# Conditioned projection, then quantized ternary-weight feed-forward with a residual

A Trainium2 kernel in raw Bass, and a series of changes to it. Each change is traced through the code, then its result is given.

The kernel turns each 128 by 256 slice of `x` on the Tensor engine, forms `(n * v + v_sum) * q_emb` on Vector and Scalar, and multiplies by `cw2` two slices at a time. Vector finds each row's quantization step, and GpSimd rounds activations and weights to integers by adding a large base. Per slice, `h_product`, a tanh-form gelu on Scalar, a second quantization and `o_product` follow in a pipeline with four `g` slots and two output banks, peeled at both ends around a `Fori` loop on each compute engine. PSUM is one tensor of eight banks that successive stages reuse, and every transfer between engines is ordered by a hand-written semaphore count. Vector adds the scaled product into `x_sb`, and SP stores the slices to `out`.

## The reference

~~~python
import numpy as np
import jax
import jax.numpy as jnp
def _softmax(x, axis=-1):
    return jax.nn.softmax(x, axis=axis)
def _gelu(x):
    return jax.nn.gelu(x, approximate=True)
def _silu(x):
    return jax.nn.silu(x)
def _sigmoid(x):
    return jax.nn.sigmoid(x)
def _layernorm(x, axis=-1, eps=1e-05):
    m = jnp.mean(x, axis=axis, keepdims=True)
    v = jnp.var(x, axis=axis, keepdims=True)
    return (x - m) / jnp.sqrt(v + eps)
def _scatter_add(tgt, idx, src, axis=0):
    return tgt.at[idx].add(src)
def _segment_sum(src, seg, n):
    return jax.ops.segment_sum(src, seg, n)
kernel_name = 'mk_adaln_ffn_d1_seqx_r8_f84b39'
def setup_inputs(seed: int=0):
    np.random.seed(seed)
    _w = jnp.asarray
    def _rec_inputs():
        import jax
        import jax.numpy as jnp
        _rk = jax.random.key(seed)
        x = -8.015e-05 + 0.9999 * jax.random.normal(jax.random.fold_in(_rk, 1), (16, 128, 256), jnp.float32)
        _lenS = 128 - jax.random.randint(jax.random.fold_in(_rk, 7), (16,), 0, max(1, 128 // 4) + 1, jnp.int32)
        _lenS2 = 128 - jax.random.randint(jax.random.fold_in(_rk, 8), (16,), 0, max(1, 128 // 4) + 1, jnp.int32)
        cond_1024 = 0.00191187 + 0.999416 * jax.random.normal(jax.random.fold_in(_rk, 11), (16, 128), jnp.float32)
        return (x, cond_1024)
    x, cond_1024 = _rec_inputs()
    def _L0_cond_setup():
        import jax, jax.numpy as jnp
        import numpy as np
        B, N, V_DIM, Q_DIM = (32, 100, 256, 128)
        key = jax.random.key(seed)
        k1, k2, k3, k4 = jax.random.split(key, 4)
        v = jax.random.normal(k1, (B, N, V_DIM), dtype=jnp.float32)
        q = jax.random.normal(k2, (B, Q_DIM), dtype=jnp.float32)
        W3 = jax.random.normal(k3, (Q_DIM, V_DIM), dtype=jnp.float32) * (1.0 / np.sqrt(Q_DIM))
        b3 = jnp.zeros((V_DIM,), dtype=jnp.float32)
        W2 = jax.random.normal(k4, (V_DIM, V_DIM), dtype=jnp.float32) * (1.0 / np.sqrt(V_DIM))
        b2 = jnp.zeros((V_DIM,), dtype=jnp.float32)
        return {'v': v, 'q': q, 'W3': W3, 'b3': b3, 'W2': W2, 'b2': b2}
    _L0_cond_all = _L0_cond_setup()
    _L0_cond_in = {k: v for k, v in _L0_cond_all.items() if k in ('W3', 'b3', 'W2', 'b2')}
    del _L0_cond_all
    def _L0_ffn_setup():
        import jax, jax.numpy as jnp
        import numpy as np
        EPS = 1e-05
        def _act_quant(x):
            scale = 127.0 / jnp.clip(jnp.max(jnp.abs(x), axis=-1, keepdims=True), EPS)
            return jnp.clip(jnp.round(x * scale), -128.0, 127.0) / scale
        def _weight_quant(w):
            scale = 1.0 / jnp.clip(jnp.mean(jnp.abs(w)), EPS)
            return jnp.clip(jnp.round(w * scale), -1.0, 1.0) / scale
        def _bitlinear(x, w):
            xq = x + jax.lax.stop_gradient(_act_quant(x) - x)
            wq = w + jax.lax.stop_gradient(_weight_quant(w) - w)
            return jnp.einsum('bsd,hd->bsh', xq, wq)
        key = jax.random.key(seed)
        k1, k2, k3 = jax.random.split(key, 3)
        B, S, D, H = (4, 512, 256, 1024)
        x = jax.random.normal(k1, (B, S, D), dtype=jnp.float32)
        w1 = jax.random.normal(k2, (H, D), dtype=jnp.float32) * (1.0 / np.sqrt(D))
        w2 = jax.random.normal(k3, (D, H), dtype=jnp.float32) * (1.0 / np.sqrt(H))
        return {'x': x, 'w1': w1, 'w2': w2}
    _L0_ffn_all = _L0_ffn_setup()
    _L0_ffn_in = {k: v for k, v in _L0_ffn_all.items() if k in ('w1', 'w2')}
    del _L0_ffn_all
    return {'x': x, 'cond_1024': cond_1024, 'L0_cond_W3': _L0_cond_in['W3'], 'L0_cond_b3': _L0_cond_in['b3'], 'L0_cond_W2': _L0_cond_in['W2'], 'L0_cond_b2': _L0_cond_in['b2'], 'L0_ffn_w1': _L0_ffn_in['w1'], 'L0_ffn_w2': _L0_ffn_in['w2']}
def reference(x, cond_1024, L0_cond_W3, L0_cond_b3, L0_cond_W2, L0_cond_b2, L0_ffn_w1, L0_ffn_w2):
    import jax
    import jax.numpy as jnp
    def _L0_cond_ref(v, q, W3, b3, W2, b2):
        import jax, jax.numpy as jnp
        import numpy as np
        B, N, V_DIM, Q_DIM = (32, 100, 256, 128)
        q_emb = jax.nn.relu(q @ W3 + b3)
        n = v.shape[1]
        v_sum = jnp.sum(v, axis=1, keepdims=True)
        x = (n * v + v_sum) * q_emb[:, None, :]
        return jax.nn.relu(x @ W2 + b2)
    def _L0_ffn_ref(x, w1, w2):
        import jax, jax.numpy as jnp
        import numpy as np
        EPS = 1e-05
        def _act_quant(x):
            scale = 127.0 / jnp.clip(jnp.max(jnp.abs(x), axis=-1, keepdims=True), EPS)
            return jnp.clip(jnp.round(x * scale), -128.0, 127.0) / scale
        def _weight_quant(w):
            scale = 1.0 / jnp.clip(jnp.mean(jnp.abs(w)), EPS)
            return jnp.clip(jnp.round(w * scale), -1.0, 1.0) / scale
        def _bitlinear(x, w):
            xq = x + jax.lax.stop_gradient(_act_quant(x) - x)
            wq = w + jax.lax.stop_gradient(_weight_quant(w) - w)
            return jnp.einsum('bsd,hd->bsh', xq, wq)
        h = _bitlinear(x, w1)
        h = jax.nn.gelu(h)
        return _bitlinear(h, w2)
    x = x + _L0_ffn_ref(_L0_cond_ref(x, cond_1024, L0_cond_W3, L0_cond_b3, L0_cond_W2, L0_cond_b2), L0_ffn_w1, L0_ffn_w2)
    return x
_drawn_inputs = setup_inputs
def setup_inputs(seed=0):
    import zlib
    import numpy as np
    out = dict(_drawn_inputs(seed))
    spreads = {'L0_cond_b3': (0.0, 0.1), 'L0_cond_b2': (0.0, 0.1)}
    factors = {}
    for name, (base, spread) in spreads.items():
        noise = np.random.default_rng([zlib.crc32(name.encode()), seed]).standard_normal(out[name].shape)
        drawn = base * np.exp(spread * noise) if base else spread * noise
        out[name] = jnp.asarray(drawn.astype(out[name].dtype))
    for name, factor in factors.items():
        out[name] = (out[name] * factor).astype(out[name].dtype)
    return out
~~~

## The kernel

This version passes the check below.

~~~python
import concourse.bass as bass
from concourse import mybir
from contextlib import ExitStack
def adaln_bit_ffn_kernel(
    nc: bass.Bass,
    x: bass.AP,
    cond: bass.AP,
    cond_w3: bass.AP,
    cond_b3: bass.AP,
    cond_w2: bass.AP,
    cond_b2: bass.AP,
    ffn_w1: bass.AP,
    ffn_w2: bass.AP,
    out: bass.AP,
):
    fp32 = mybir.dt.float32
    bf16 = mybir.dt.bfloat16
    fp16 = mybir.dt.float16
    ALU = mybir.AluOpType
    ACT = mybir.ActivationFunctionType
    AX = mybir.AxisListType
    B, N, D = x.shape
    Q = cond.shape[1]
    H = ffn_w1.shape[0]
    P = 128
    C = D // P
    K = H // P
    KH = K // 2
    HH = H // 2
    W = H * D
    EPS = 1e-5
    QMAX = 127.0
    Y_BASE = 128.0
    G_BASE = 1536.0
    W_BASE = 1.5 * 2.0 ** 23
    H_BANK = 512
    U = 2
    PAIRS = B // U
    Y_LAG, YT_LAG = 2, 4
    XT_SLOTS = 3
    G_LAG, O_LAG = 3, 4
    G_SLOTS, O_SLOTS = 4, 2
    B_PEEL = 4
    LAST = (B - 1) % G_SLOTS
    WARM_UP = 8
    X_LOADS = [(0, 2), (2, 4), (4, 6), (6, 8), (8, 12), (12, B)]
    ctx = ExitStack()
    with ctx:
        def sb(name, shape, dt):
            return ctx.enter_context(nc.sbuf_tensor(name, shape, dt))
        def sem(name):
            return ctx.enter_context(nc.semaphore(name))
        x_sb = sb("x_sb", [P, B, D], fp32)
        cond_sb = sb("cond_sb", [B + C, Q], fp32)
        condT = sb("condT", [Q, B + C], fp32)
        cw3 = sb("cw3", [Q, D], fp32)
        cw2 = sb("cw2", [P, C, D], fp32)
        cb2 = sb("cb2", [P, D], fp32)
        w1_f = sb("w1_f", [P, K * D], fp32)
        w2_f = sb("w2_f", [P, C * H], fp32)
        w1_q = sb("w1_q", [P, K, D], bf16)
        w2_q = sb("w2_q", [P, C, H], bf16)
        w1T = sb("w1T", [P, C, H], bf16)
        w2T = sb("w2T", [P, K, D], bf16)
        abs_scratch = sb("abs_scratch", [P, 2, K * D], fp32)
        ident = sb("ident", [P, P], fp32)
        ident_bf = sb("ident_bf", [P, P], bf16)
        ident_h = sb("ident_h", [P, P], fp16)
        ones = sb("ones", [P, P], fp32)
        minus_base = sb("minus_base", [P, 1], fp32)
        q = sb("q", [P, B, C], fp32)
        n_q = sb("n_q", [P, B, C], fp32)
        x_sum = sb("x_sum", [P, 2, U, C], fp32)
        x_sum_q = sb("x_sum_q", [P, 2, U, C], fp32)
        w_rows = sb("w_rows", [P, 2], fp32)
        w_mean = sb("w_mean", [P, 2], fp32)
        w_neg = sb("w_neg", [P, 2], fp32)
        w_inv = sb("w_inv", [P, 2], fp32)
        xxT = sb("xxT", [P, XT_SLOTS, U, C, N], fp32)
        y = sb("y", [P, 2, U, D], fp32)
        y_max = sb("y_max", [P, 2, U], fp32)
        y_step = sb("y_step", [P, B], fp32)
        y_inv = sb("y_inv", [P, 2, U], fp32)
        yq = sb("yq", [P, 2, U, D], bf16)
        yqT = sb("yqT", [P, C, B * N], bf16)
        h_scale = sb("h_scale", [P, B], fp32)
        g = sb("g", [P, G_SLOTS, H], fp32)
        g_max = sb("g_max", [P, G_SLOTS], fp32)
        g_step = sb("g_step", [P, G_SLOTS], fp32)
        g_inv = sb("g_inv", [P, G_SLOTS], fp32)
        o_scale = sb("o_scale", [P, B], fp32)
        gq = sb("gq", [P, G_SLOTS, H], fp16)
        half_max = sb("half_max", [P, 2], fp32)
        gqT = sb("gqT", [P, G_SLOTS, K, N], bf16)
        banks = ctx.enter_context(nc.psum_tensor("banks", [P, 8, H_BANK], fp32))
        xT_ps = [banks[:, s, :].rearrange("p (u c n) -> p u c n", u=U, c=C) for s in (0, 1)]
        y_ps = [banks[:, s, :].rearrange("p (u d) -> p u d", u=U) for s in (2, 3)]
        yqT_ps = [banks[:, s, 0:U * D // 2].bitcast(bf16) for s in (4, 5)]
        w1T_ps = [banks[:, s, :].bitcast(bf16) for s in (6, 7)]
        w2T_ps = [banks[:, s, :].bitcast(bf16) for s in (2, 3)]
        small_ps = banks[:, 7, :]
        h_ps = [banks[:, 6:8, :], banks[:, 0:2, :]]
        gT_ps = [banks[:, s, :].bitcast(fp16) for s in (4, 5)]
        o_ps = [banks[:, s, 0:D] for s in (2, 3)]
        x_in = [sem(f"x_in{n}") for n in range(len(X_LOADS))]
        cond_in, cw3_in, cw2_in, cb2_in = (sem(n) for n in ("cond_in", "cw3_in", "cw2_in", "cb2_in"))
        w1_in, w2_in, stored = sem("w1_in"), sem("w2_in"), sem("stored")
        zeroed, ident_ok, ident16_ok, ones_ok = (sem(n) for n in ("zeroed", "ident_ok", "ident16_ok", "ones_ok"))
        condT_ps_ok, condT_ok, q_ps_ok, q_ok, n_q_ok = (
            sem(n) for n in ("condT_ps_ok", "condT_ok", "q_ps_ok", "q_ok", "n_q_ok"))
        w_rows_ok = [sem("w1_rows_ok"), sem("w2_rows_ok")]
        w_total_ok, w_mean_ok, w_inv_ok, w_clip_ok, w_based_ok = (
            sem(n) for n in ("w_total_ok", "w_mean_ok", "w_inv_ok", "w_clip_ok", "w_based_ok"))
        w_q_ok, wT_ps_ok, wT_act, wT_dve = (sem(n) for n in ("w_q_ok", "wT_ps_ok", "wT_act", "wT_dve"))
        xT_ps_ok, x_sum_ok, x_sum_q_ok, xxT_ok = (sem(n) for n in ("xT_ps_ok", "x_sum_ok", "x_sum_q_ok", "xxT_ok"))
        y_ps_ok, y_ok = sem("y_ps_ok"), sem("y_ok")
        y_step_ok, y_inv_ok, yq_ok, yqT_ps_ok, yqT_ok, h_scale_ok = (
            sem(n) for n in ("y_step_ok", "y_inv_ok", "yq_ok", "yqT_ps_ok", "yqT_ok", "h_scale_ok"))
        h_ok, g_ok, g_max_ok, g_step_ok, g_inv_ok, gq_ok = (
            sem(n) for n in ("h_ok", "g_ok", "g_max_ok", "g_step_ok", "g_inv_ok", "gq_ok"))
        gT_ps_ok, gqT_ok = sem("gT_ps_ok"), sem("gqT_ok")
        h_half_ok, g_half_ok, half_max_ok, gq_half_ok, gT_half_ok, gqT_half_ok = (
            sem(n) for n in ("h_half_ok", "g_half_ok", "half_max_ok", "gq_half_ok", "gT_half_ok", "gqT_half_ok"))
        o_scale_ok, o_ps_ok, o_ok = sem("o_scale_ok"), sem("o_ps_ok"), sem("o_ok")
        waited = sem("waited")
        block = ctx.enter_context(nc.Block())
        def wait_apart(eng, s, value):
            eng.wait_ge(s, value)
            eng.sem_inc(waited, 1)
        def early(t, n):
            return isinstance(t, int) and t < n
        @block.sync
        def _(sp):
            def load_x(n):
                a, b = X_LOADS[n]
                sp.dma_start(x_sb[:, a:b, :], x[a:b].rearrange("b n d -> n b d")).then_inc(x_in[n], 16)
            load_x(0)
            sp.dma_start(cw3[:, :], cond_w3).then_inc(cw3_in, 16)
            load_x(1)
            load_x(2)
            load_x(3)
            sp.dma_start(w1_f[:, :].rearrange("p (k d) -> p k d", k=K),
                         ffn_w1.rearrange("(k p) d -> p k d", p=P)).then_inc(w1_in, 16)
            load_x(4)
            sp.dma_start(w2_f[:, :].rearrange("p (c h) -> p c h", c=C),
                         ffn_w2.rearrange("(c p) h -> p c h", p=P)).then_inc(w2_in, 16)
            load_x(5)
            with sp.Fori(0, B) as t:
                sp.wait_ge(o_ok, O_SLOTS + t + 1)
                sp.dma_start(out[bass.ds(t, 1)].rearrange("b n d -> n b d"),
                             x_sb[:, bass.ds(t, 1), :]).then_inc(stored, 16)
            sp.wait_ge(stored, 16 * B)
        @block.gpsimd
        def _(pool):
            nc.gpsimd.memset(ident[:, :], 0.0).then_inc(zeroed, 1)
            pool.wait_ge(zeroed, 1)
            nc.gpsimd.affine_select(out=ident[:, :], in_=ident[:, :], compare_op=ALU.not_equal, fill=1.0,
                                    base=0, pattern=[[-1, P]], channel_multiplier=1).then_inc(ident_ok, 1)
            def y_integers(p):
                pool.wait_ge(y_inv_ok, p + 1)
                if p >= 2:
                    pool.wait_ge(yqT_ps_ok, p - 1)
                for u in range(U):
                    last = nc.gpsimd.tensor_scalar(yq[:, p % 2, u, :], y[:, p % 2, u, :], y_inv[:, p % 2, u:u + 1],
                                                   Y_BASE, ALU.mult, ALU.add)
                last.then_inc(yq_ok, 1)
            def w_based(n, w_f):
                pool.wait_ge(w_clip_ok, n + 1)
                nc.gpsimd.tensor_scalar(w_f[:, :], w_f[:, :], w_inv[:, n:n + 1], W_BASE,
                                        ALU.mult, ALU.add).then_inc(w_based_ok, 1)
            def w_integers(n, w_f, w_q):
                pool.wait_ge(w_based_ok, n + 1)
                nc.gpsimd.tensor_scalar(w_q, w_f[:, :], -W_BASE, 1.0, ALU.add, ALU.mult).then_inc(w_q_ok, 1)
            def g_integers(t, s):
                pool.wait_ge(g_inv_ok, t + 1)
                if not early(t, G_SLOTS):
                    wait_apart(pool, gT_ps_ok, t + 1 - G_SLOTS)
                nc.gpsimd.tensor_scalar(gq[:, s, :], g[:, s, :], g_inv[:, s:s + 1], G_BASE,
                                        ALU.mult, ALU.add).then_inc(gq_ok, 1)
            y_integers(0)
            y_integers(1)
            w_based(0, w1_f)
            y_integers(2)
            w_integers(0, w1_f, w1_q[:, :, :].rearrange("p k d -> p (k d)"))
            y_integers(3)
            w_based(1, w2_f)
            y_integers(4)
            w_integers(1, w2_f, w2_q[:, :, :].rearrange("p c h -> p (c h)"))
            y_integers(5)
            y_integers(6)
            g_integers(0, 0)
            y_integers(7)
            for t in range(1, B_PEEL):
                g_integers(t, t)
            with pool.Fori(B_PEEL, B - B_PEEL - 3, G_SLOTS) as i:
                for u in range(G_SLOTS):
                    g_integers(i + u, u)
            for t in range(B - B_PEEL, B - 1):
                g_integers(t, t % G_SLOTS)
            pool.wait_ge(g_inv_ok, B)
            pool.wait_ge(gT_ps_ok, B - G_SLOTS)
            nc.gpsimd.tensor_scalar(gq[:, LAST, HH:H], g[:, LAST, HH:H], g_inv[:, LAST:LAST + 1], G_BASE,
                                    ALU.mult, ALU.add).then_inc(gq_ok, 1)
        @block.scalar
        def _(act):
            act.dma_start(cond_sb[0:B, :], cond).then_inc(cond_in, 16)
            act.dma_start(cond_sb[B:B + C, :], cond_b3.rearrange("(c d) -> c d", c=C)).then_inc(cond_in, 16)
            act.dma_start(cw2[:, :, :], cond_w2.rearrange("(c p) e -> p c e", p=P)).then_inc(cw2_in, 16)
            act.dma_start(cb2[:, :], cond_b2.rearrange("(o e) -> o e", o=1).broadcast_to([P, D])).then_inc(cb2_in, 16)
            nc.scalar.preload_act_table(ACT.Gelu_apprx_tanh)
            def scaled_x(p):
                act.wait_ge(x_sum_q_ok, p + 1)
                if p == 0:
                    act.wait_ge(n_q_ok, 1)
                if p >= XT_SLOTS:
                    act.wait_ge(y_ps_ok, p + 1 - XT_SLOTS)
                for u in range(U):
                    for c in range(C):
                        last = nc.scalar.activation(xxT[:, p % XT_SLOTS, u, c, :], xT_ps[p % 2][:, u, c, :], ACT.Identity,
                                                    scale=n_q[:, U * p + u, c:c + 1], bias=x_sum_q[:, p % 2, u, c:c + 1])
                    last.then_inc(xxT_ok, 1)
            def turned_y(p):
                act.wait_ge(yqT_ps_ok, p + 1)
                nc.scalar.activation(
                    yqT[:, :, U * p * N:U * (p + 1) * N].rearrange("p c (u n) -> p u c n", u=U),
                    yqT_ps[p % 2].rearrange("p (u c n) -> p u c n", u=U, c=C),
                    ACT.Relu, bias=minus_base[:, :]).then_inc(yqT_ok, 1)
            def w_abs(n, w_f, w_in):
                act.wait_ge(w_in, 16)
                nc.scalar.activation(abs_scratch[:, n, :], w_f[:, :], ACT.Abs,
                                     accum_out=w_rows[:, n:n + 1]).then_inc(w_rows_ok[n], 1)
            def w_turned(n, wT_part, wT_ps):
                act.wait_ge(wT_ps_ok, n + 1)
                nc.scalar.copy(wT_part, wT_ps[0]).then_inc(wT_act, 1)
            for j in range(PAIRS):
                if j == 3:
                    w_abs(0, w1_f, w1_in)
                if j == PAIRS - 1:
                    w_turned(0, w1T[:, 0, :], w1T_ps)
                scaled_x(j)
                if j == 4:
                    w_abs(1, w2_f, w2_in)
                if j >= YT_LAG:
                    turned_y(j - YT_LAG)
            def gelu(t, s):
                act.wait_ge(h_ok, t + 1)
                if not early(t, G_SLOTS):
                    act.wait_ge(gq_ok, t + 1 - G_SLOTS)
                nc.scalar.activation(g[:, s, :], h_ps[s % 2].rearrange("p b n -> p (b n)"), ACT.Gelu_apprx_tanh,
                                     scale=h_scale[:, bass.ds(t, 1)]).then_inc(g_ok, 1)
            def turned_g(t, s):
                act.wait_ge(gT_ps_ok, t + 1)
                nc.scalar.activation(gqT[:, s, :, :].rearrange("p k n -> p (k n)"), gT_ps[s % 2], ACT.Copy,
                                     bias=-G_BASE).then_inc(gqT_ok, 1)
            act.wait_ge(h_scale_ok, 1)
            gelu(0, 0)
            turned_y(PAIRS - 4)
            gelu(1, 1)
            turned_y(PAIRS - 3)
            turned_y(PAIRS - 2)
            gelu(2, 2)
            w_turned(1, w2T[:, 0:KH, :].rearrange("p k d -> p (k d)"), w2T_ps)
            turned_y(PAIRS - 1)
            turned_g(0, 0)
            gelu(3, 3)
            act.wait_ge(h_scale_ok, 2)
            with act.Fori(B_PEEL, B - B_PEEL - 3, G_SLOTS) as i:
                for u in range(G_SLOTS):
                    turned_g(i + u - G_LAG, (u - G_LAG) % G_SLOTS)
                    gelu(i + u, u)
            for i in range(B - B_PEEL, B - 1):
                turned_g(i - G_LAG, (i - G_LAG) % G_SLOTS)
                gelu(i, i % G_SLOTS)
            turned_g(B - 1 - G_LAG, (B - 1 - G_LAG) % G_SLOTS)
            act.wait_ge(h_half_ok, 1)
            act.wait_ge(gq_ok, B - G_SLOTS)
            nc.scalar.activation(g[:, LAST, 0:HH], h_ps[LAST % 2][:, 0, :], ACT.Gelu_apprx_tanh,
                                 scale=h_scale[:, B - 1:B]).then_inc(g_half_ok, 1)
            act.wait_ge(h_ok, B)
            nc.scalar.activation(g[:, LAST, HH:H], h_ps[LAST % 2][:, 1, :], ACT.Gelu_apprx_tanh,
                                 scale=h_scale[:, B - 1:B]).then_inc(g_ok, 1)
            for t in range(B - G_LAG, B - 1):
                turned_g(t, t % G_SLOTS)
            act.wait_ge(gT_half_ok, 1)
            nc.scalar.activation(gqT[:, LAST, 0:KH, :].rearrange("p k n -> p (k n)"), gT_ps[1][:, 0:HH], ACT.Copy,
                                 bias=-G_BASE).then_inc(gqT_half_ok, 1)
        @block.vector
        def _(dve):
            nc.vector.memset(ones[:, :], 1.0).then_inc(ones_ok, 1)
            nc.vector.memset(minus_base[:, :], -Y_BASE)
            dve.wait_ge(ident_ok, 1)
            nc.vector.tensor_copy(ident_bf[:, :], ident[:, :]).then_inc(ident16_ok, 1)
            nc.vector.tensor_copy(ident_h[:, :], ident[:, :]).then_inc(ident16_ok, 1)
            def sums_of_x(p):
                dve.wait_ge(xT_ps_ok, p + 1)
                if p >= 2:
                    dve.wait_ge(x_sum_q_ok, p - 1)
                nc.vector.tensor_reduce(x_sum[:, p % 2], xT_ps[p % 2], AX.X, ALU.add).then_inc(x_sum_ok, 1)
            def sums_times_q(p):
                dve.wait_ge(x_sum_ok, p + 1)
                if p >= 2:
                    dve.wait_ge(xxT_ok, U * (p - 1))
                nc.vector.tensor_tensor(out=x_sum_q[:, p % 2], in0=x_sum[:, p % 2], in1=q[:, U * p:U * (p + 1), :],
                                        op=ALU.mult).then_inc(x_sum_q_ok, 1)
            dve.wait_ge(condT_ps_ok, 1)
            nc.vector.tensor_copy(condT[:, :], small_ps[:, 0:B + C]).then_inc(condT_ok, 1)
            sums_of_x(0)
            dve.wait_ge(condT_ok, 1)
            dve.wait_ge(q_ps_ok, 1)
            for c in range(C):
                nc.vector.tensor_scalar(q[:, :, c], small_ps[:, (c + 2) * B:(c + 3) * B], condT[:, B + c:B + c + 1], 0.0,
                                        ALU.add, ALU.max).then_inc(q_ok, 1)
            dve.wait_ge(q_ok, C)
            nc.vector.tensor_scalar(n_q[:, :, :], q[:, :, :], float(N), None, ALU.mult).then_inc(n_q_ok, 1)
            sums_times_q(0)
            def y_and_scale(p):
                s = p % 2
                dve.wait_ge(y_ps_ok, p + 1)
                if p >= 2:
                    dve.wait_ge(yq_ok, p - 1)
                for u in range(U):
                    nc.vector.tensor_tensor_reduce(out=y[:, s, u, :], in0=y_ps[s][:, u, :], in1=cb2[:, :], scale=1.0,
                                                   scalar=EPS, op0=ALU.add, op1=ALU.max,
                                                   accum_out=y_max[:, s, u:u + 1]).then_inc(y_ok, 1)
                dve.wait_ge(y_ok, U * (p + 1))
                nc.vector.tensor_scalar(y_step[:, U * p:U * (p + 1)], y_max[:, s, :], 1.0 / QMAX, None,
                                        ALU.mult).then_inc(y_step_ok, 1)
                dve.wait_ge(y_step_ok, p + 1)
                nc.vector.reciprocal(y_inv[:, s, :], y_step[:, U * p:U * (p + 1)]).then_inc(y_inv_ok, 1)
            def w_scale_and_clip(n, w_f):
                dve.wait_ge(w_total_ok, n + 1)
                nc.vector.tensor_scalar(w_mean[:, n:n + 1], small_ps[:, 4 * B + n:4 * B + n + 1], 1.0 / W, EPS,
                                        ALU.mult, ALU.max).then_inc(w_mean_ok, 1)
                dve.wait_ge(w_mean_ok, n + 1)
                nc.vector.tensor_scalar(w_neg[:, n:n + 1], w_mean[:, n:n + 1], -1.0, None, ALU.mult)
                nc.vector.reciprocal(w_inv[:, n:n + 1], w_mean[:, n:n + 1]).then_inc(w_inv_ok, 1)
                dve.wait_ge(w_inv_ok, n + 1)
                nc.vector.tensor_scalar(w_f[:, :], w_f[:, :], w_mean[:, n:n + 1], w_neg[:, n:n + 1],
                                        ALU.min, ALU.max).then_inc(w_clip_ok, 1)
            def w_turned(n, wT_part, wT_ps):
                dve.wait_ge(wT_ps_ok, n + 1)
                nc.vector.tensor_copy(wT_part, wT_ps[1]).then_inc(wT_dve, 1)
            def scale_of_h(a, b):
                dve.wait_ge(y_step_ok, b)
                nc.vector.tensor_scalar(h_scale[:, U * a:U * b], y_step[:, U * a:U * b], w_mean[:, 0:1], None,
                                        ALU.mult).then_inc(h_scale_ok, 1)
            dve.sem_inc(o_ok, O_SLOTS)
            for j in range(1, PAIRS):
                if j == PAIRS - 1:
                    w_turned(0, w1T[:, 1, :], w1T_ps)
                sums_of_x(j)
                sums_times_q(j)
                if j == 4:
                    w_scale_and_clip(0, w1_f)
                if j == 6:
                    w_scale_and_clip(1, w2_f)
                if j == PAIRS - 1:
                    scale_of_h(0, PAIRS - 3)
                if j == Y_LAG:
                    dve.wait_ge(cb2_in, 16)
                if j >= Y_LAG:
                    y_and_scale(j - Y_LAG)
            def g_largest(t, s):
                dve.wait_ge(g_ok, t + 1)
                nc.vector.tensor_reduce(g_max[:, s:s + 1], g[:, s, :], AX.X, ALU.max,
                                        apply_absolute_value=True).then_inc(g_max_ok, 1)
            def g_scale(t, s):
                dve.wait_ge(g_max_ok, t + 1)
                nc.vector.tensor_scalar(g_step[:, s:s + 1], g_max[:, s:s + 1], EPS, 1.0 / QMAX,
                                        ALU.max, ALU.mult).then_inc(g_step_ok, 1)
                dve.wait_ge(g_step_ok, t + 1)
                nc.vector.reciprocal(g_inv[:, s:s + 1], g_step[:, s:s + 1]).then_inc(g_inv_ok, 1)
                nc.vector.tensor_scalar(o_scale[:, bass.ds(t, 1)], g_step[:, s:s + 1], w_mean[:, 1:2], None,
                                        ALU.mult).then_inc(o_scale_ok, 1)
            def output(t, s):
                dve.wait_ge(o_ps_ok, t + 1)
                dve.wait_ge(o_scale_ok, t + 1)
                x_t = x_sb[:, bass.ds(t, 1), :].rearrange("p b d -> p (b d)")
                nc.vector.scalar_tensor_tensor(out=x_t, in0=o_ps[s % O_SLOTS], scalar=o_scale[:, bass.ds(t, 1)],
                                               in1=x_t, op0=ALU.mult, op1=ALU.add).then_inc(o_ok, 1)
            y_and_scale(PAIRS - 2)
            for i in range(B_PEEL):
                g_largest(i, i)
                g_scale(i, i)
                if i == 0:
                    y_and_scale(PAIRS - 1)
                    scale_of_h(PAIRS - 3, PAIRS)
                if i == 1:
                    w_turned(1, w2T[:, KH:K, :].rearrange("p k d -> p (k d)"), w2T_ps)
            with dve.Fori(B_PEEL, B - B_PEEL - 3, G_SLOTS) as i:
                for u in range(G_SLOTS):
                    g_largest(i + u, u)
                    output(i + u - O_LAG, u)
                    g_scale(i + u, u)
            for i in range(B - B_PEEL, B - 1):
                g_largest(i, i % G_SLOTS)
                output(i - O_LAG, i % G_SLOTS)
                g_scale(i, i % G_SLOTS)
            dve.wait_ge(g_half_ok, 1)
            nc.vector.tensor_reduce(half_max[:, 0:1], g[:, LAST, 0:HH], AX.X, ALU.max,
                                    apply_absolute_value=True).then_inc(half_max_ok, 1)
            dve.wait_ge(g_ok, B)
            nc.vector.tensor_reduce(half_max[:, 1:2], g[:, LAST, HH:H], AX.X, ALU.max,
                                    apply_absolute_value=True).then_inc(half_max_ok, 1)
            dve.wait_ge(half_max_ok, 2)
            nc.vector.tensor_tensor(out=g_max[:, LAST:LAST + 1], in0=half_max[:, 0:1], in1=half_max[:, 1:2],
                                    op=ALU.max).then_inc(g_max_ok, 1)
            g_scale(B - 1, LAST)
            dve.wait_ge(g_inv_ok, B)
            dve.wait_ge(gT_ps_ok, B - G_SLOTS)
            nc.vector.tensor_scalar(gq[:, LAST, 0:HH], g[:, LAST, 0:HH], g_inv[:, LAST:LAST + 1], G_BASE,
                                    ALU.mult, ALU.add).then_inc(gq_half_ok, 1)
            for t in range(B - O_LAG - 1, B - 2):
                output(t, t % G_SLOTS)
            dve.wait_ge(gT_ps_ok, B)
            nc.vector.tensor_scalar(gqT[:, LAST, KH:K, :].rearrange("p k n -> p (k n)"), gT_ps[0][:, 0:HH], -G_BASE,
                                    None, ALU.add).then_inc(gqT_ok, 1)
            for t in range(B - 2, B):
                output(t, t % G_SLOTS)
        @block.tensor
        def _(pe):
            def turn_x(p):
                for n, (a, b) in enumerate(X_LOADS):
                    if a == U * p:
                        pe.wait_ge(x_in[n], 16)
                if p >= 2:
                    pe.wait_ge(xxT_ok, U * (p - 1))
                for u in range(U):
                    for c in range(C):
                        last = nc.tensor.transpose(xT_ps[p % 2][:, u, c, :], x_sb[:, U * p + u, c * P:(c + 1) * P],
                                                   ident[:, :])
                last.then_inc(xT_ps_ok, 1)
            def y_product(p):
                if p >= 2:
                    pe.wait_ge(y_ok, U * (p - 1))
                for u in range(U):
                    pe.wait_ge(xxT_ok, U * p + u + 1)
                    for c in range(C):
                        last = nc.tensor.matmul(y_ps[p % 2][:, u, :], xxT[:, p % XT_SLOTS, u, c, :], cw2[:, c, :],
                                                start=c == 0, stop=c == C - 1)
                last.then_inc(y_ps_ok, 1)
            def turn_y(p):
                pe.wait_ge(yq_ok, p + 1)
                if p >= 2:
                    pe.wait_ge(yqT_ok, p - 1)
                for u in range(U):
                    for c in range(C):
                        at = (u * C + c) * N
                        last = nc.tensor.transpose(yqT_ps[p % 2][:, at:at + N], yq[:, p % 2, u, c * P:(c + 1) * P],
                                                   ident_bf[:, :])
                last.then_inc(yqT_ps_ok, 1)
            def w_total(n):
                pe.wait_ge(w_rows_ok[n], 1)
                if n == 0:
                    pe.wait_ge(q_ok, C)
                if n == 1:
                    pe.wait_ge(w_mean_ok, 1)
                nc.tensor.matmul(small_ps[:, 4 * B + n:4 * B + n + 1], ones[:, :], w_rows[:, n:n + 1],
                                 start=True, stop=True).then_inc(w_total_ok, 1)
            def turn_w1():
                pe.wait_ge(w_q_ok, 1)
                pe.wait_ge(w_mean_ok, 2)
                for c in range(C):
                    for k in range(K):
                        last = nc.tensor.transpose(w1T_ps[c][:, k * P:(k + 1) * P], w1_q[:, k, c * P:(c + 1) * P],
                                                   ident_bf[:, :])
                last.then_inc(wT_ps_ok, 1)
            def turn_w2():
                pe.wait_ge(w_q_ok, 2)
                pe.wait_ge(y_ok, B)
                for k in range(K):
                    for c in range(C):
                        at = (k % KH) * D + c * P
                        last = nc.tensor.transpose(w2T_ps[k // KH][:, at:at + P], w2_q[:, c, k * P:(k + 1) * P],
                                                   ident_bf[:, :])
                last.then_inc(wT_ps_ok, 1)
            def turn_cond():
                pe.wait_ge(cond_in, 32)
                nc.tensor.transpose(small_ps[:, 0:B + C], cond_sb[:, :], ident[0:B + C, 0:B + C]).then_inc(condT_ps_ok, 1)
            def q_product():
                pe.wait_ge(condT_ok, 1)
                pe.wait_ge(cw3_in, 16)
                for c in range(C):
                    at = (c + 2) * B
                    last = nc.tensor.matmul(small_ps[:, at:at + B], cw3[:, c * P:(c + 1) * P], condT[:, 0:B],
                                            start=True, stop=True)
                last.then_inc(q_ps_ok, 1)
            pe.wait_ge(ones_ok, 1)
            for _ in range(WARM_UP):
                nc.tensor.matmul(banks[:, 6, 0:P], ones[:, :], ones[:, :], start=True, stop=True)
            pe.wait_ge(ident_ok, 1)
            turn_cond()
            turn_x(0)
            q_product()
            turn_x(1)
            pe.wait_ge(ident16_ok, 2)
            pe.wait_ge(cw2_in, 16)
            for j in range(2, PAIRS):
                turn_x(j)
                if j == 4:
                    w_total(0)
                if j == 6:
                    w_total(1)
                if j == PAIRS - 1:
                    turn_w1()
                y_product(j - Y_LAG)
                if j >= YT_LAG:
                    turn_y(j - YT_LAG)
            def h_product(t, s):
                if not early(t, 2):
                    pe.wait_ge(g_ok, t - 1)
                for c in range(C):
                    for n in range(H // H_BANK):
                        last = nc.tensor.matmul(h_ps[s % 2][:, n, :], yqT[:, c, bass.ds(t * N, N)],
                                                w1T[:, c, n * H_BANK:(n + 1) * H_BANK], start=c == 0, stop=c == C - 1)
                last.then_inc(h_ok, 1)
            def turn_g(t, s):
                pe.wait_ge(gq_ok, t + 1)
                for k in range(K):
                    last = nc.tensor.transpose(gT_ps[s % 2][:, k * N:(k + 1) * N], gq[:, s, k * P:(k + 1) * P],
                                               ident_h[:, :])
                last.then_inc(gT_ps_ok, 1)
            def o_product(t, s):
                pe.wait_ge(gqT_ok, t + 1)
                pe.wait_ge(o_ok, t + 1)
                for k in range(K):
                    last = nc.tensor.matmul(o_ps[s % O_SLOTS], gqT[:, s, k, :], w2T[:, k, :],
                                            start=k == 0, stop=k == K - 1)
                last.then_inc(o_ps_ok, 1)
            pe.wait_ge(wT_act, 1)
            pe.wait_ge(wT_dve, 1)
            h_product(0, 0)
            y_product(PAIRS - 2)
            turn_y(PAIRS - 4)
            pe.wait_ge(xxT_ok, B)
            h_product(1, 1)
            y_product(PAIRS - 1)
            turn_y(PAIRS - 3)
            turn_y(PAIRS - 2)
            h_product(2, 2)
            turn_w2()
            turn_y(PAIRS - 1)
            pe.wait_ge(yqT_ok, PAIRS - 1)
            turn_g(0, 0)
            h_product(3, 3)
            pe.wait_ge(yqT_ok, PAIRS)
            pe.wait_ge(wT_act, 2)
            pe.wait_ge(wT_dve, 2)
            with pe.Fori(B_PEEL, B - B_PEEL - 3, G_SLOTS) as i:
                for u in range(G_SLOTS):
                    turn_g(i + u - G_LAG, (u - G_LAG) % G_SLOTS)
                    h_product(i + u, u)
                    o_product(i + u - O_LAG, (u - O_LAG) % G_SLOTS)
            for i in range(B - B_PEEL, B - 1):
                turn_g(i - G_LAG, (i - G_LAG) % G_SLOTS)
                h_product(i, i % G_SLOTS)
                o_product(i - O_LAG, (i - O_LAG) % G_SLOTS)
            turn_g(B - 1 - G_LAG, (B - 1 - G_LAG) % G_SLOTS)
            pe.wait_ge(g_ok, B - 2)
            for n, done in enumerate([h_half_ok, h_ok]):
                for c in range(C):
                    last = nc.tensor.matmul(h_ps[LAST % 2][:, n, :], yqT[:, c, (B - 1) * N:B * N],
                                            w1T[:, c, n * H_BANK:(n + 1) * H_BANK], start=c == 0, stop=c == C - 1)
                last.then_inc(done, 1)
            for t in range(B - 1 - O_LAG, B - 2):
                o_product(t, t % G_SLOTS)
                if t + 2 <= B - 2:
                    turn_g(t + 2, (t + 2) % G_SLOTS)
            pe.wait_ge(gq_half_ok, 1)
            for k in range(KH):
                last = nc.tensor.transpose(gT_ps[1][:, k * N:(k + 1) * N], gq[:, LAST, k * P:(k + 1) * P], ident_h[:, :])
            last.then_inc(gT_half_ok, 1)
            pe.wait_ge(gq_ok, B)
            pe.wait_ge(gqT_ok, B - 1)
            for k in range(KH):
                last = nc.tensor.transpose(gT_ps[0][:, k * N:(k + 1) * N], gq[:, LAST, (KH + k) * P:(KH + k + 1) * P],
                                           ident_h[:, :])
            last.then_inc(gT_ps_ok, 1)
            o_product(B - 2, (B - 2) % G_SLOTS)
            pe.wait_ge(o_ok, B)
            for half, done in enumerate([gqT_half_ok, gqT_ok]):
                pe.wait_ge(done, B if half else 1)
                for k in range(half * KH, (half + 1) * KH):
                    last = nc.tensor.matmul(o_ps[LAST % O_SLOTS], gqT[:, LAST, k, :], w2T[:, k, :],
                                            start=k == 0, stop=k == K - 1)
            last.then_inc(o_ps_ok, 1)
_INS = ['x', 'cond_1024', 'L0_cond_W3', 'L0_cond_b3', 'L0_cond_W2', 'L0_cond_b2', 'L0_ffn_w1', 'L0_ffn_w2']
_OUT = ((16, 128, 256), 'float32')
def kernel(**inputs):
    import numpy as _np
    import concourse.bacc as _bacc
    from concourse import mybir as _mybir
    from concourse.bass_utils import run_bass_kernel_spmd as _run
    nc = _bacc.Bacc("TRN2", target_bir_lowering=False, num_devices=1)
    arrays, args = {}, []
    for name in _INS:
        a = _np.ascontiguousarray(inputs[name])
        arrays[f"in_{name}_dram"] = a
        args.append(nc.dram_tensor(f"in_{name}_dram", a.shape, _mybir.dt.from_np(a.dtype), kind="ExternalInput").ap())
    shape, dtype = _OUT
    args.append(nc.dram_tensor("out_dram", shape, _mybir.dt.from_np(_np.dtype(dtype)), kind="ExternalOutput").ap())
    adaln_bit_ffn_kernel(nc, *args)
    r = _run(nc, [arrays], core_ids=[0])
    return r.results[0]["out_dram"]
~~~

## The check

Each version is built for the chip and then run in the instruction-level simulator with its race detector on. The run must end, and the outputs must be finite and agree with the reference within bounds. A version can fail by a data race (a PSUM bank conflict among them), a semaphore race, a deadlock, NaN or inf, wrong values, a read of memory that it has not written, or a refusal by the build. The simulator fills memory that was never written with NaN and refuses most reads of bytes that still belong to an earlier tile.

## Change 1, to the kernel above

~~~diff
--- before.py
+++ after.py
@@ -42,6 +42,7 @@
     G_SLOTS, O_SLOTS = 4, 2
     B_PEEL = 4
     LAST = (B - 1) % G_SLOTS
+    W_TOTAL_AT = [4, 6]
     WARM_UP = 8
     X_LOADS = [(0, 2), (2, 4), (4, 6), (6, 8), (8, 12), (12, B)]
     ctx = ExitStack()
@@ -127,6 +128,9 @@
         def wait_apart(eng, s, value):
             eng.wait_ge(s, value)
             eng.sem_inc(waited, 1)
+        def store_one(eng, t):
+            eng.wait_ge(o_ok, O_SLOTS + t + 1)
+            eng.dma_start(out[t:t + 1].rearrange("b n d -> n b d"), x_sb[:, t:t + 1, :]).then_inc(stored, 16)
         def early(t, n):
             return isinstance(t, int) and t < n
         @block.sync
@@ -145,11 +149,13 @@
             sp.dma_start(w2_f[:, :].rearrange("p (c h) -> p c h", c=C),
                          ffn_w2.rearrange("(c p) h -> p c h", p=P)).then_inc(w2_in, 16)
             load_x(5)
-            with sp.Fori(0, B) as t:
-                sp.wait_ge(o_ok, O_SLOTS + t + 1)
-                sp.dma_start(out[bass.ds(t, 1)].rearrange("b n d -> n b d"),
-                             x_sb[:, bass.ds(t, 1), :]).then_inc(stored, 16)
-            sp.wait_ge(stored, 16 * B)
+            with sp.Fori(0, B - B_PEEL - (U - 1), U) as t:
+                sp.wait_ge(o_ok, O_SLOTS + t + U)
+                sp.dma_start(out[bass.ds(t, U)].rearrange("b n d -> n b d"),
+                             x_sb[:, bass.ds(t, U), :]).then_inc(stored, 16)
+            for t in range(B - B_PEEL, B, 2):
+                store_one(sp, t)
+            sp.wait_ge(stored, 16 * ((B - B_PEEL) // U + B_PEEL))
         @block.gpsimd
         def _(pool):
             nc.gpsimd.memset(ident[:, :], 0.0).then_inc(zeroed, 1)
@@ -284,6 +290,8 @@
             act.wait_ge(gT_half_ok, 1)
             nc.scalar.activation(gqT[:, LAST, 0:KH, :].rearrange("p k n -> p (k n)"), gT_ps[1][:, 0:HH], ACT.Copy,
                                  bias=-G_BASE).then_inc(gqT_half_ok, 1)
+            for t in range(B - B_PEEL + 1, B, 2):
+                store_one(act, t)
         @block.vector
         def _(dve):
             nc.vector.memset(ones[:, :], 1.0).then_inc(ones_ok, 1)
@@ -350,10 +358,8 @@
                     w_turned(0, w1T[:, 1, :], w1T_ps)
                 sums_of_x(j)
                 sums_times_q(j)
-                if j == 4:
-                    w_scale_and_clip(0, w1_f)
-                if j == 6:
-                    w_scale_and_clip(1, w2_f)
+                if j in W_TOTAL_AT:
+                    w_scale_and_clip(W_TOTAL_AT.index(j), [w1_f, w2_f][W_TOTAL_AT.index(j)])
                 if j == PAIRS - 1:
                     scale_of_h(0, PAIRS - 3)
                 if j == Y_LAG:
@@ -402,6 +408,7 @@
             dve.wait_ge(g_ok, B)
             nc.vector.tensor_reduce(half_max[:, 1:2], g[:, LAST, HH:H], AX.X, ALU.max,
                                     apply_absolute_value=True).then_inc(half_max_ok, 1)
+            output(B - 1 - O_LAG, LAST)
             dve.wait_ge(half_max_ok, 2)
             nc.vector.tensor_tensor(out=g_max[:, LAST:LAST + 1], in0=half_max[:, 0:1], in1=half_max[:, 1:2],
                                     op=ALU.max).then_inc(g_max_ok, 1)
@@ -410,7 +417,7 @@
             dve.wait_ge(gT_ps_ok, B - G_SLOTS)
             nc.vector.tensor_scalar(gq[:, LAST, 0:HH], g[:, LAST, 0:HH], g_inv[:, LAST:LAST + 1], G_BASE,
                                     ALU.mult, ALU.add).then_inc(gq_half_ok, 1)
-            for t in range(B - O_LAG - 1, B - 2):
+            for t in range(B - O_LAG, B - 2):
                 output(t, t % G_SLOTS)
             dve.wait_ge(gT_ps_ok, B)
             nc.vector.tensor_scalar(gqT[:, LAST, KH:K, :].rearrange("p k n -> p (k n)"), gT_ps[0][:, 0:HH], -G_BASE,
@@ -430,10 +437,10 @@
                         last = nc.tensor.transpose(xT_ps[p % 2][:, u, c, :], x_sb[:, U * p + u, c * P:(c + 1) * P],
                                                    ident[:, :])
                 last.then_inc(xT_ps_ok, 1)
-            def y_product(p):
+            def y_product(p, tiles=range(U)):
                 if p >= 2:
                     pe.wait_ge(y_ok, U * (p - 1))
-                for u in range(U):
+                for u in tiles:
                     pe.wait_ge(xxT_ok, U * p + u + 1)
                     for c in range(C):
                         last = nc.tensor.matmul(y_ps[p % 2][:, u, :], xxT[:, p % XT_SLOTS, u, c, :], cw2[:, c, :],
~~~

The change stores most output in pairs, splits the last four stores between the SP and ACT queues, moves one `output` call earlier, and adds `W_TOTAL_AT` and a `tiles` argument to `y_product`. Two things are to be checked: whether the final `stored` target equals the increments of all stores issued, and whether `output(B - 1 - O_LAG, LAST)` waits only on work that needs nothing later from the Vector engine.

`sp.Fori(0, B - B_PEEL - (U - 1), U)` is a loop from 0 below 11 in steps of 2, so six trips store slices 0 to 11. Each trip waits for `o_ok` at `O_SLOTS + t + U`, the starting 2 plus outputs 0 to t + 1. `store_one` then takes 12 and 14 on SP and 13 and 15 on ACT. Ten stores add 16 each, and the last wait asks for 16 * (6 + 4) = 160. The ACT stores end that queue and hold back no compute.

`output(B - 1 - O_LAG, LAST)` is `output(11, 3)`, which needs `o_ps_ok` and `o_scale_ok` at 12. `g_scale(11, 3)` in the Vector loop gave the second. `o_product(11, 3)` needs `gqT_ok` at 12 and `o_ok` at 12, that is outputs 0 to 9, and Vector has already passed output 10. Ahead of it, Tensor needs `gq_ok` at 13, which rests on `g_scale(12, 0)`, and `g_ok` at 14. None needs the final `g_scale`. The later calls cover 12 to 15, so each output runs once.

Verdict: it passes the check.

Result: the version passed the check.

## Change 2, on top of change 1

~~~diff
--- before.py
+++ after.py
@@ -358,8 +358,10 @@
                     w_turned(0, w1T[:, 1, :], w1T_ps)
                 sums_of_x(j)
                 sums_times_q(j)
-                if j in W_TOTAL_AT:
-                    w_scale_and_clip(W_TOTAL_AT.index(j), [w1_f, w2_f][W_TOTAL_AT.index(j)])
+                if j == 4:
+                    w_scale_and_clip(0, w1_f)
+                if j == 6:
+                    w_scale_and_clip(1, w2_f)
                 if j == PAIRS - 1:
                     scale_of_h(0, PAIRS - 3)
                 if j == Y_LAG:
@@ -393,7 +395,7 @@
                     scale_of_h(PAIRS - 3, PAIRS)
                 if i == 1:
                     w_turned(1, w2T[:, KH:K, :].rearrange("p k d -> p (k d)"), w2T_ps)
-            with dve.Fori(B_PEEL, B - B_PEEL - 3, G_SLOTS) as i:
+            with dve.Fori(B_PEEL, B - 3, G_SLOTS) as i:
                 for u in range(G_SLOTS):
                     g_largest(i + u, u)
                     output(i + u - O_LAG, u)
@@ -445,7 +447,8 @@
                     for c in range(C):
                         last = nc.tensor.matmul(y_ps[p % 2][:, u, :], xxT[:, p % XT_SLOTS, u, c, :], cw2[:, c, :],
                                                 start=c == 0, stop=c == C - 1)
-                last.then_inc(y_ps_ok, 1)
+                if U - 1 in tiles:
+                    last.then_inc(y_ps_ok, 1)
             def turn_y(p):
                 pe.wait_ge(yq_ok, p + 1)
                 if p >= 2:
@@ -502,15 +505,15 @@
             turn_x(1)
             pe.wait_ge(ident16_ok, 2)
             pe.wait_ge(cw2_in, 16)
+            y_product(0, [0])
             for j in range(2, PAIRS):
                 turn_x(j)
-                if j == 4:
-                    w_total(0)
-                if j == 6:
-                    w_total(1)
                 if j == PAIRS - 1:
                     turn_w1()
-                y_product(j - Y_LAG)
+                if j in W_TOTAL_AT:
+                    y_product(j - Y_LAG, [0])
+                    w_total(W_TOTAL_AT.index(j))
+                y_product(j - Y_LAG, [1] if j == Y_LAG or j in W_TOTAL_AT else range(U))
                 if j >= YT_LAG:
                     turn_y(j - YT_LAG)
             def h_product(t, s):
~~~

The change splits some `y_product` calls into single tiles around `w_total`, spells out the `w_scale_and_clip` steps again, and changes the Vector loop's bound to `B - 3`. Two things are to be checked: whether `y_ps_ok` rises once per pair, after both tiles are written, and whether the Vector loop and the steps after it together handle each `t` of `g_largest`, `output` and `g_scale` exactly once.

Pair 0 runs tile 0 before the Tensor loop and tile 1 at j = 2; pairs 2 and 4 run tile 0, `w_total`, then tile 1; the other pairs use `range(U)`. `if U - 1 in tiles` holds only for the call that contains tile 1, so `y_ps_ok` rises eight times. The Trainium skill's page "TensorE: Matmul & The Clock Gate" states that matmuls complete in program order, so tile 0 is written by then.

`dve.Fori(B_PEEL, B - 3, G_SLOTS)` runs from 4 below 13 in steps of 4: trips 4, 8 and 12, hence t = 4 to 15 and outputs 0 to 11. The code after it still runs t = 12, 13, 14 and outputs 8, 9, 10 a second time.

The repeated `output(8, 0)` reads `o_ps[0]`, bank 2, behind waits for `o_ps_ok` and `o_scale_ok` at 9, long met. Vector's strongest wait on `o_ps_ok` was 12, in `output(11, 3)`. Meanwhile `o_product(12, 0)` writes the same columns once `gqT_ok` reaches 13 and `o_ok` 13; twelve outputs have raised `o_ok` to 14. Neither access waits for the other. The repeat would also add into `x_sb` slice 8 twice, but this unordered read comes first.

Verdict: it fails with a data race.

Result: the version failed with a data race.

~~~text
PsumBankConflict: PSUM bank conflict (core 0): DVE READ(banks) and the earlier PE WRITE(banks) both use PSUM bank 2, partitions 0-31, and nothing orders them: the earlier instruction is PE instruction #421 and engine DVE is only synchronized with PE instructions through #405. Two engines may not access one 2048-byte PSUM bank within the same 32-partition quadrant at the same time, reads included and whether or not their bytes overlap (here partitions 0-127 on PE and 0-127 on DVE): the bank is one single-ported RAM per partition and the hardware does not arbitrate. On trn2 the NEFF runs to completion and NRT reports TRAINIUM_NC_ERROR_TYPE_PSUM_COLLISION (NRT_EXEC_COMPLETED_WITH_ERR, code 1004), a colliding read can return corrupted data and a colliding Activation or DVE write is mostly dropped; measured for every pairing of a PE write, an Activation read or write and a DVE read or write in one block, clean across quadrants and across banks. Order the two with a semaphore wait, or put them on different banks. (neuron-cc's scheduler fences such pairs, in a pass concourse does not run; Tile serializes the accesses to each PSUM bank.)
[cut]
~~~

## Change 3, on top of change 1

~~~diff
--- before.py
+++ after.py
@@ -445,7 +445,8 @@
                     for c in range(C):
                         last = nc.tensor.matmul(y_ps[p % 2][:, u, :], xxT[:, p % XT_SLOTS, u, c, :], cw2[:, c, :],
                                                 start=c == 0, stop=c == C - 1)
-                last.then_inc(y_ps_ok, 1)
+                if U - 1 in tiles:
+                    last.then_inc(y_ps_ok, 1)
             def turn_y(p):
                 pe.wait_ge(yq_ok, p + 1)
                 if p >= 2:
@@ -502,15 +503,15 @@
             turn_x(1)
             pe.wait_ge(ident16_ok, 2)
             pe.wait_ge(cw2_in, 16)
+            y_product(0, [0])
             for j in range(2, PAIRS):
                 turn_x(j)
-                if j == 4:
-                    w_total(0)
-                if j == 6:
-                    w_total(1)
                 if j == PAIRS - 1:
                     turn_w1()
-                y_product(j - Y_LAG)
+                if j in W_TOTAL_AT:
+                    y_product(j - Y_LAG, [0])
+                    w_total(W_TOTAL_AT.index(j))
+                y_product(j - Y_LAG, [1] if j == Y_LAG or j in W_TOTAL_AT else range(U))
                 if j >= YT_LAG:
                     turn_y(j - YT_LAG)
             def h_product(t, s):
~~~

The change runs the first tile of `y_product(0)` before the loop, places `w_total` between the two tiles of `y_product` at the steps in `W_TOTAL_AT`, and makes the `y_ps_ok` increment conditional. Two things are to be checked: whether `y_ps_ok` rises once per pair, after both tiles are written, and whether the reordered waits on `xxT_ok`, `y_ok` and `w_rows_ok` can all be met without a cycle.

Pair 0 has tile 0 before the loop and tile 1 at j = 2. Pairs 2 and 4, at j = 4 and 6, call `[0]`, then `w_total`, then `[1]`. Pairs 1, 3, 5, 6 and 7 use both tiles in one call. `if U - 1 in tiles` is true once per pair, on tile 1's last matmul, giving eight increments. The Trainium skill's page "TensorE: Matmul & The Clock Gate" states that matmuls complete in program order, so each increment also covers tile 0.

`y_product(0, [0])` waits for `xxT_ok` at 1; that needs `turn_x(0)` and `q_product`, both issued earlier. At j = 4, `turn_x(4)` has already waited for `xxT_ok` at 6, and `y_ok` at 2 comes from pair 0's `y_and_scale`. `w_total(0)` needs `w_abs(0)`, which follows `scaled_x(2)` on ACT. At j = 6, `y_ok` at 6 needs `y_and_scale(2)`, behind `w_total(0)` and pair 2. `w_total(1)` needs `w_abs(1)`, behind `scaled_x(4)` with `y_ps_ok` at 2, and `w_mean_ok` at 1. Every wait points to earlier Tensor work, and `w_total` writes bank 7, apart from `y_ps` in banks 2 and 3.

Verdict: it passes the check.

Result: the version passed the check.
